# A change to a kernel

A Trainium2 kernel in Tile. Each change is traced through the code before it is run; then its result is given, and at the end why.

## The inputs

From the reference program:

~~~python
kernel_name = 'mk_recurrent_d1_jaxref_r4_bd9711'
_drawn_inputs = setup_inputs
def setup_inputs(seed: int=0):
    np.random.seed(seed)
    _w = jnp.asarray
    def _L0_attn_setup():
        import jax, jax.numpy as jnp
        import numpy as np
        BH = 32
        BW = 32
        key = jax.random.key(seed)
        k1, k2, k3, k4 = jax.random.split(key, 4)
        B, S, K, N = (2, 512, 1024, 1024)
        data = jax.random.normal(k1, (B, S, K), dtype=jnp.float32)
        weight = jax.random.normal(k2, (N, K), dtype=jnp.float32) * 0.02
        bias = jax.random.normal(k3, (N,), dtype=jnp.float32) * 0.02
        Nb, Kb = (N // BH, K // BW)
        block_on = jax.random.uniform(k4, (Nb, Kb)) < 0.3
        mask = jnp.repeat(jnp.repeat(block_on, BH, axis=0), BW, axis=1).astype(jnp.int32)
        return {'data': data, 'mask': mask, 'weight': weight, 'bias': bias}
    _L0_attn_in = _L0_attn_setup()
    def _L0_ffn_setup():
        import jax, jax.numpy as jnp
        import numpy as np
        import math
        B, S, IN, OUT = (4, 512, 1024, 1024)
        E, R, K = (8, 64, 128)
        SCALE = 64.0 / 64.0
        MULTIPLIER = 1.0
        key = jax.random.key(seed)
        ks = jax.random.split(key, 6)
        return {'x': jax.random.normal(ks[0], (B, S, IN), jnp.float32), 'W_org': jax.random.normal(ks[1], (OUT, IN), jnp.float32) * 0.02, 'lora_down': jax.random.normal(ks[2], (E, IN, R), jnp.float32) * 0.02, 'lora_up': jax.random.normal(ks[3], (E, R, OUT), jnp.float32) * 0.02, 'lora_keys': jax.random.normal(ks[4], (E, K), jnp.float32), 'Wq': jax.random.normal(ks[5], (K, IN), jnp.float32) * 0.02}
    _L0_ffn_in = _L0_ffn_setup()
    _d = {'L0_attn_data': _L0_attn_in['data'], 'L0_attn_mask': _L0_attn_in['mask'], 'L0_attn_weight': _L0_attn_in['weight'], 'L0_attn_bias': _L0_attn_in['bias'], 'L0_ffn_W_org': _L0_ffn_in['W_org'], 'L0_ffn_lora_down': _L0_ffn_in['lora_down'], 'L0_ffn_lora_up': _L0_ffn_in['lora_up'], 'L0_ffn_lora_keys': _L0_ffn_in['lora_keys'], 'L0_ffn_Wq': _L0_ffn_in['Wq']}
    _x0 = _d['L0_attn_data']
    _d['L0_attn_data'] = jax.random.normal(jax.random.fold_in(jax.random.key(seed), 1), (2, 1024, 1024), dtype=_x0.dtype)
    del _x0
    return _d
def setup_inputs(seed=0):
    import zlib
    import numpy as np
    out = dict(_drawn_inputs(seed))
    spreads = {}
    factors = {'L0_attn_bias': 8.0,
     'L0_ffn_lora_down': 8.0,
     'L0_ffn_lora_up': 8.0,
     'L0_ffn_lora_keys': 8.0,
     'L0_ffn_Wq': 8.0}
    for name, (base, spread) in spreads.items():
        noise = np.random.default_rng([zlib.crc32(name.encode()), seed]).standard_normal(out[name].shape)
        drawn = base * np.exp(spread * noise) if base else spread * noise
        out[name] = jnp.asarray(drawn.astype(out[name].dtype))
    for name, factor in factors.items():
        out[name] = (out[name] * factor).astype(out[name].dtype)
    return out
~~~

## The kernel

This version passes the check below. Lines that stand in the diff are not repeated here, as marked.

~~~python
import math
from contextlib import ExitStack
import concourse.bass as bass
import concourse.tile as tile
from concourse import mybir
from concourse._compat import with_exitstack
from concourse.masks import make_identity
F32 = mybir.dt.float32
F32R = mybir.dt.float32r
BF16 = mybir.dt.bfloat16
I32 = mybir.dt.int32
AF = mybir.ActivationFunctionType
ALU = mybir.AluOpType
AX = mybir.AxisListType
P = 128
B = 2
S = 1024
D = 1024
NKT = D // P
NH = 512
NQ = 256
# ... lines 22 to 27 stand in the diff
    tc: tile.TileContext,
    x: bass.AP,
    xT: bass.AP,
    mask: bass.AP,
    wT: bass.AP,
    bias: bass.AP,
    worgT: bass.AP,
    down: bass.AP,
    up: bass.AP,
    keysT: bass.AP,
    wqT: bass.AP,
    out: bass.AP,
):
    nc = tc.nc
    cpool = ctx.enter_context(tc.tile_pool(name="const", bufs=1))
    wpool = ctx.enter_context(tc.tile_pool(name="wslot", bufs=2))
    xpool = ctx.enter_context(tc.tile_pool(name="xg", bufs=2))
    cupool = ctx.enter_context(tc.tile_pool(name="cu", bufs=1))
    stash_p = ctx.enter_context(tc.tile_pool(name="stash", bufs=8))
    nat = ctx.enter_context(tc.tile_pool(name="nat", bufs=3))
    stage = ctx.enter_context(tc.tile_pool(name="stage", bufs=2))
    small = ctx.enter_context(tc.tile_pool(name="small", bufs=2))
    ps_acc = ctx.enter_context(tc.tile_pool(name="ps_acc", bufs=4, space=bass.MemoryType.PSUM))
    ps_w = ctx.enter_context(tc.tile_pool(name="ps_w", bufs=2, space=bass.MemoryType.PSUM))
    ps_s = ctx.enter_context(tc.tile_pool(name="ps_s", bufs=2, space=bass.MemoryType.PSUM))
    ident = cpool.tile([P, P], F32, name="ident")
    make_identity(nc, ident)
    ones_r = cpool.tile([P, P], F32R, name="ones_r")
    nc.vector.memset(ones_r.bitcast(F32), 1.0)
    inv_s = cpool.tile([P, 1], F32, name="inv_s")
    nc.vector.memset(inv_s, 1.0 / S)
    mhalf = cpool.tile([P, 1], F32, name="mhalf")
    nc.vector.memset(mhalf, -0.5)
    ebase = cpool.tile([P, E_], F32, name="ebase")
    nc.vector.memset(ebase, math.e)
    expand = cpool.tile([P, NKT * P], BF16, name="expand")
    nc.vector.memset(expand, 1.0)
    ex4 = expand.rearrange("p (kb i) -> p kb i", i=32)
    nc.gpsimd.affine_select(
        out=ex4, in_=ex4, compare_op=ALU.is_ge, fill=0.0, base=0,
        pattern=[[-4, 32], [0, 32]], channel_multiplier=1,
    )
    nc.gpsimd.affine_select(
        out=ex4, in_=ex4, compare_op=ALU.is_ge, fill=0.0, base=3,
        pattern=[[4, 32], [0, 32]], channel_multiplier=-1,
    )
    pick4 = cpool.tile([P, 4], F32, name="pick4")
    nc.vector.tensor_reduce(pick4, ident.rearrange("p (a j) -> p j a", j=4), AX.X, ALU.add)
    keys_sb = cpool.tile([P, E_], F32, name="keys_sb")
    bias_bc = cpool.tile([P, D], F32, name="bias_bc")
    wq_sb = cpool.tile([P, NKT, P], F32, name="wq_sb")
    m_sb = cpool.tile([P, NKT, 32], F32, name="m_sb")
    rstd = cpool.tile([P, B * TPB], F32, name="rstd")
# ... lines 81 to 193 stand in the diff
                mp[:, kt, :], lhsT=expand[:, kt * P : (kt + 1) * P],
# ... lines 195 to 200 stand in the diff
        st = stage.tile([P, NH], F32, name="ws", tag="st", bufs=6)
        nc.sync.dma_start(st, wT[kt * P : (kt + 1) * P, h * NH : (h + 1) * NH])
        nc.vector.tensor_tensor(
            st.rearrange("p (b i) -> p b i", i=32),
            st.rearrange("p (b i) -> p b i", i=32),
            m_sb[:, kt, 16 * h : 16 * (h + 1)].unsqueeze(2).to_broadcast([P, 16, 32]),
            ALU.mult,
        )
# ... lines 209 to 271 stand in the diff
        for c in range(4):
            st = stage.tile([P, NH], F32, name="us", tag="st", bufs=6)
            nc.sync.dma_start(st, up[c * P : (c + 1) * P, h * NH : (h + 1) * NH])
            s = csel[b][:, c : c + 1]
            hi = t[:, c, 0, :]
            nc.scalar.activation(hi, st, AF.Copy, scale=s)
            nc.vector.scalar_tensor_tensor(
# ... lines 279 to 314 stand in the diff
            nc.vector.tensor_tensor(o, ps, bias_bc[:, c0 : c0 + n], ALU.add)
        else:
            t = b * TPB + i
            nc.vector.scalar_tensor_tensor(
                o, ps, rstd[:, t : t + 1], bias_bc[:, c0 : c0 + n], ALU.mult, ALU.add
            )
# ... lines 321 to 425 stand in the diff
    a = {k: np.asarray(v) for k, v in inputs.items()}
    x = a["L0_attn_data"].reshape(B * S, D)
    mask = a["L0_attn_mask"].reshape(8, 4, 32, 32, 32).transpose(0, 3, 1, 2, 4).reshape(8, P, D)
    down = (
        a["L0_ffn_lora_down"].transpose(0, 2, 1).reshape(4, P, NKT, P).transpose(2, 1, 0, 3)
    )
    return {
        "x": x,
        "xT": x.T,
        "mask": mask,
        "wT": a["L0_attn_weight"].T,
        "bias": a["L0_attn_bias"],
        "worgT": a["L0_ffn_W_org"].T,
        "down": down,
        "up": a["L0_ffn_lora_up"].reshape(E_ * R_, D),
        "keysT": a["L0_ffn_lora_keys"].T,
        "wqT": a["L0_ffn_Wq"].T,
    }
def kernel(**inputs):
    import numpy as np
    import concourse.bacc as bacc
    from concourse.bass_utils import run_bass_kernel_spmd
    nc = bacc.Bacc("TRN2", target_bir_lowering=False, num_devices=1, dynamic_dma_scratch_size=SCRATCH)
    arrays, args = {}, []
    laid = _layout(inputs)
    for name in _ORDER:
        v = np.ascontiguousarray(laid[name])
        arrays[f"in_{name}_dram"] = v
        args.append(
            nc.dram_tensor(f"in_{name}_dram", v.shape, mybir.dt.from_np(v.dtype), kind="ExternalInput").ap()
        )
    args.append(nc.dram_tensor("out_0_dram", (B * S, D), F32, kind="ExternalOutput").ap())
    with tile.TileContext(nc, schedule_with_timeline_sim=True) as tc:
        kernel_body(tc, *args)
    r = run_bass_kernel_spmd(nc, [arrays], core_ids=[0])
    return r.results[0]["out_0_dram"].reshape(B, S, D)
SCRATCH = 1024
~~~

## The check

Each version is built for the chip and then run in the instruction-level simulator with its race detector on. The run must end, and the outputs must be finite and agree with the reference within bounds. A version can fail by a data race, a semaphore race, a deadlock, NaN or inf, wrong values, a read of memory that it has not written, or a refusal by the build. The simulator fills memory that was never written with NaN and refuses most reads of bytes that still belong to an earlier tile. Tile gives a tile its slot at its first write; tiles of one tag take their slots in the order in which the code first writes them, while other ready work may be reordered; a deadlock over slots is found when the kernel is built.

## Change 1, to the kernel above

~~~diff
--- before.py
+++ after.py
@@ -22,6 +22,7 @@
 TPB = S // P
 E_, R_, KQ = 8, 64, 128
 EPS = 1e-5
+NWARM = 13
 @with_exitstack
 def kernel_body(
     ctx: ExitStack,
@@ -81,113 +82,90 @@
     acc = [cpool.tile([P, D], F32, name=f"acc{b}", tag="acc") for b in range(B)]
     xg = {}
     negm = {}
-    def stats(t, xn):
-        st = small.tile([P, 2, 6], F32, name="st", bufs=3)
-        for h in range(2):
-            nc.vector.bn_stats(st[:, h, :], xn[:, h * NH : (h + 1) * NH])
+    stat = {}
+    def bn(t, xn, h):
+        if t not in stat:
+            stat[t] = small.tile([P, 2, 6], F32, name="st", bufs=4)
+        nc.vector.bn_stats(stat[t][:, h, :], xn[:, h * NH : (h + 1) * NH])
+    def rstd_of(t):
         mv = small.tile([P, 2], F32, name="mv", bufs=10)
-        nc.vector.bn_aggr(mv, st)
+        nc.vector.bn_aggr(mv, stat[t])
         ve = small.tile([P, 1], F32, name="ve", bufs=3)
-        nc.gpsimd.tensor_scalar(ve, mv[:, 1:2], EPS, None, ALU.add)
-        r = rstd[:, t : t + 1]
-        nc.gpsimd.tensor_tensor(r, ve, mhalf, ALU.pow)
+        nc.vector.tensor_scalar(ve, mv[:, 1:2], EPS, None, ALU.add)
+        nc.gpsimd.tensor_tensor(rstd[:, t : t + 1], ve, mhalf, ALU.pow)
+        negm[t] = mv[:, 0:1]
+    def shift_of(t):
         mr = small.tile([P, 1], F32, name="mr", bufs=3)
-        nc.gpsimd.tensor_scalar(mr, mv[:, 0:1], r, -1.0, ALU.mult, ALU.mult)
-        return mv[:, 0:1], mr
-    def normed(b, i, src, dst):
-        t = b * TPB + i
-        mean, mr = stats(t, src)
-        negm[t] = mean
-        nc.scalar.activation(dst, src, AF.Identity, bias=mr, scale=rstd[:, t : t + 1])
+        nc.vector.tensor_scalar(mr, negm[t], rstd[:, t : t + 1], -1.0, ALU.mult, ALU.mult)
+        stat[t] = mr
+    def norm(t, src, dst):
+        nc.scalar.activation(dst, src, AF.Identity, bias=stat[t], scale=rstd[:, t : t + 1])
     def nat_tile(b, i):
         t = b * TPB + i
         xn = nat.tile([P, D], F32, name="xnat", tag="nat")
         nc.sync.dma_start(xn, x[t * P : (t + 1) * P, :])
+        bn(t, xn, 0)
+        bn(t, xn, 1)
+        rstd_of(t)
+        shift_of(t)
         if i == 0:
-            normed(b, i, xn, acc[b])
+            norm(t, xn, acc[b])
         else:
-            normed(b, i, xn, xn)
+            norm(t, xn, xn)
             nc.vector.tensor_tensor(acc[b], acc[b], xn, ALU.add)
     def group(b, g):
         if (b, g) not in xg:
             xg[(b, g)] = xpool.tile([P, NKT, 2, NH], F32R, name="xgrp", tag="xg")
         return xg[(b, g)]
-    def tok_direct(b, i, xn):
-        t = b * TPB + i
-        for h in range(2):
-            nc.sync.dma_start(xn[:, h * NH : (h + 1) * NH], x[t * P : (t + 1) * P, h * NH : (h + 1) * NH])
-        normed(b, i, xn, xn)
-        g, j = divmod(i, 4)
+    turned = {}
+    def turn(key, src_cols):
+        pool, tag = ((ps_s, "ps_s"), (ps_w, "psw"))[len(turned) % 2]
+        pt = pool.tile([P, 4, P], F32, name="pt", tag=tag)
+        for k in range(4):
+            nc.tensor.transpose(pt[:, k, :], src_cols(k), ident)
+        turned[key] = pt
+    mean_ps = {}
+    def spread_means(b, g):
+        dh = stage.tile([P, 4, P], F32R, name="dh", tag="st", bufs=6)
+        dl = stage.tile([P, 4, P], F32R, name="dl", tag="st", bufs=6)
+        for j in range(4):
+            m = negm[b * TPB + 4 * g + j]
+            nc.vector.tensor_scalar(dh[:, j, :], ident, m, None, ALU.mult)
+            nc.vector.scalar_tensor_tensor(
+                dl[:, j, :], ident, m, dh[:, j, :].bitcast(F32), ALU.mult, ALU.subtract
+            )
+        ps = ps_s.tile([P, NH], F32, name="mean_ps", tag="ps_s")
+        nc.tensor.matmul(ps, lhsT=ones_r, rhs=dh.rearrange("p j t -> p (j t)"), start=True, stop=False)
+        nc.tensor.matmul(ps, lhsT=ones_r, rhs=dl.rearrange("p j t -> p (j t)"), start=False, stop=True)
+        mean_ps[(b, g)] = ps
+    def xprep(b, g, kt):
         dst = group(b, g)
-        cols = slice(j * P, (j + 1) * P)
-        for h in range(2):
-            pool, tag = ((ps_s, "ps_s"), (ps_w, "psw"))[h]
-            pt = pool.tile([P, 4, P], F32, name="pt", tag=tag)
-            for k in range(4):
-                kt = 4 * h + k
-                nc.tensor.transpose(pt[:, k, :], xn[:, kt * P : (kt + 1) * P], ident)
-            hi = dst[:, 4 * h : 4 * h + 4, 0, cols]
-            nc.scalar.copy(hi, pt)
-            nc.vector.tensor_tensor(dst[:, 4 * h : 4 * h + 4, 1, cols], pt, hi.bitcast(F32), ALU.subtract)
-    def turn_group(b, g, xs, sums):
-        dst = group(b, g)
-        for kt in range(NKT):
-            pool, tag = ((ps_s, "ps_s"), (ps_w, "psw"))[kt % 2]
-            pt = pool.tile([P, NH], F32, name="pt", tag=tag)
-            for j in range(4):
-                nc.tensor.transpose(pt[:, j * P : (j + 1) * P], xs[:, j, kt * P : (kt + 1) * P], ident)
-            hi = dst[:, kt, 0, :]
-            nc.scalar.activation(hi, pt, AF.Copy, accum_out=sums[:, kt : kt + 1])
-            nc.vector.tensor_tensor(dst[:, kt, 1, :], pt, hi.bitcast(F32), ALU.subtract)
-    mean_ps = {}
-    def mean_row(b, g):
-        mean_ps[(b, g)] = ps_s.tile([P, NH], F32, name="mean_ps", tag="ps_s")
-    def mean_tile(b, i):
-        t = b * TPB + i
-        g, j = divmod(i, 4)
-        dh = small.tile([P, P], F32R, name="dh")
-        dl = small.tile([P, P], F32R, name="dl")
-        nc.vector.tensor_scalar(dh, ident, negm[t], None, ALU.mult)
+        t0 = b * S + g * NH
+        st = stage.tile([P, NH], F32, name="xt", tag="st", bufs=6)
+        nc.sync.dma_start(st, xT[kt * P : (kt + 1) * P, t0 : t0 + NH])
+        nc.vector.tensor_tensor(st, st, mean_ps[(b, g)], ALU.subtract)
+        hi = dst[:, kt, 0, :]
+        nc.scalar.copy(hi, st)
+        nc.vector.tensor_tensor(dst[:, kt, 1, :], st, hi.bitcast(F32), ALU.subtract)
+    msum = {}
+    spread = {}
+    def mask_sum(qr, c, mt, eng):
+        if c == 0:
+            msum[qr] = small.tile([P, 2], F32, name="s2")
+        o = msum[qr][:, c : c + 1]
+        if eng is nc.scalar:
+            nc.scalar.activation(mt.bitcast(F32), mt, AF.Copy, accum_out=o)
+        else:
+            nc.vector.tensor_reduce(o, mt, AX.X, ALU.add)
+    def mask_spread(qr):
+        r4 = small.tile([P, 2, 4], BF16, name="r4")
         nc.vector.scalar_tensor_tensor(
-            dl, ident, negm[t], dh.bitcast(F32), ALU.mult, ALU.subtract
+            r4, msum[qr].unsqueeze(2).to_broadcast([P, 2, 4]), 0.0,
+            pick4.unsqueeze(1).to_broadcast([P, 2, 4]), ALU.is_gt, ALU.mult,
         )
-        o = mean_ps[(b, g)][:, j * P : (j + 1) * P]
-        nc.tensor.matmul(o, lhsT=ones_r, rhs=dh, start=True, stop=False)
-        nc.tensor.matmul(o, lhsT=ones_r, rhs=dl, start=False, stop=True)
-    def xprep(b, g, off, ntok):
-        dst = group(b, g)
-        nk = NH // ntok
-        t0 = b * S + g * NH + off
-        for k0 in range(0, NKT, nk):
-            st = stage.tile([P, nk, ntok], F32, name="xt", tag="st", bufs=6)
-            nc.sync.dma_start(
-                st,
-                xT[k0 * P : (k0 + nk) * P, t0 : t0 + ntok].rearrange(
-                    "(k p) t -> p k t", p=P
-                ),
-            )
-            mb = mean_ps[(b, g)][:, off : off + ntok].unsqueeze(1).to_broadcast([P, nk, ntok])
-            nc.vector.tensor_tensor(st, st, mb, ALU.subtract)
-            hi = dst[:, k0 : k0 + nk, 0, off : off + ntok]
-            nc.scalar.copy(hi, st)
-            nc.vector.tensor_tensor(
-                dst[:, k0 : k0 + nk, 1, off : off + ntok], st, hi.bitcast(F32), ALU.subtract
-            )
-    def mask_quarter(qr, hold=None):
-        s2 = small.tile([P, 2], F32, name="s2")
-        for c in range(2):
-            mt = hold[:, c, :] if hold is not None else nat.tile([P, D], I32, name="mt", tag="nat")
-            nc.sync.dma_start(mt, mask[2 * qr + c])
-            nc.scalar.activation(mt.bitcast(F32), mt, AF.Copy, accum_out=s2[:, c : c + 1])
-        on = small.tile([P, 2], F32, name="on")
-        nc.vector.tensor_scalar(on, s2, 0.0, None, ALU.is_gt)
-        r4 = small.tile([P, 2, 4], BF16, name="r4")
-        nc.vector.tensor_tensor(
-            r4,
-            on.unsqueeze(2).to_broadcast([P, 2, 4]),
-            pick4.unsqueeze(1).to_broadcast([P, 2, 4]),
-            ALU.mult,
-        )
+        spread[qr] = r4
+    def mask_apply(qr):
+        r4 = spread[qr]
         mp = ps_s.tile([P, NKT, 8], F32, name="mp", tag="ps_s")
         for kt in range(NKT):
             nc.tensor.matmul(
@@ -195,6 +173,13 @@
                 rhs=r4.rearrange("p a b -> p (a b)"), start=True, stop=True,
             )
         nc.vector.tensor_copy(m_sb[:, :, 8 * qr : 8 * (qr + 1)], mp)
+    def mask_part(qr, c):
+        mt = nat.tile([P, D], I32, name="mt", tag="nat")
+        nc.sync.dma_start(mt, mask[2 * qr + c])
+        mask_sum(qr, c, mt, nc.vector)
+        if c == 1:
+            mask_spread(qr)
+            mask_apply(qr)
     def new_slot():
         return wpool.tile([P, NKT, 2, NH], F32R, name="slot", tag="w")
     def s_chunk(dst, h, kt):
@@ -209,63 +194,53 @@
         hi = dst[:, kt, 0, :]
         nc.scalar.copy(hi, st)
         nc.vector.tensor_tensor(dst[:, kt, 1, :], st, hi.bitcast(F32), ALU.subtract)
-    def s_quarter(dst, qr, hold):
-        c0 = qr * NQ
-        cols = slice(c0 % NH, c0 % NH + NQ)
-        for k0 in range(0, NKT, 4):
-            nc.sync.dma_start(
-                hold[:, k0 : k0 + 4, :],
-                wT[k0 * P : (k0 + 4) * P, c0 : c0 + NQ].rearrange("(k p) n -> p k n", p=P),
-            )
-        for k0 in range(0, NKT, 2):
-            st = hold[:, k0 : k0 + 2, :]
-            for kt in range(k0, k0 + 2):
-                v = hold[:, kt, :].rearrange("p (b i) -> p b i", i=32)
-                eng = nc.gpsimd if qr == 1 or kt % 2 else nc.vector
-                eng.tensor_tensor(
-                    v, v, m_sb[:, kt, 8 * qr : 8 * (qr + 1)].unsqueeze(2).to_broadcast([P, 8, 32]), ALU.mult
-                )
-            hi = dst[:, k0 : k0 + 2, 0, cols]
-            nc.scalar.copy(hi, st)
-            nc.vector.tensor_tensor(dst[:, k0 : k0 + 2, 1, cols], st, hi.bitcast(F32), ALU.subtract)
     csel = {}
     def coeffs(b, sums=None):
-        mp = ps_s.tile([P, NKT], F32, name="mxp", tag="ps_s")
-        for kt in range(NKT):
-            nc.tensor.matmul(
-                mp[:, kt : kt + 1], lhsT=acc[b][:, kt * P : (kt + 1) * P], rhs=inv_s, start=True, stop=True
-            )
-        ms = small.tile([P, NKT], F32, name="ms")
-        if sums is None:
-            nc.vector.tensor_copy(ms, mp)
-        else:
-            nc.vector.scalar_tensor_tensor(ms, sums, 1.0 / S, mp, ALU.mult, ALU.add)
-        qp = ps_s.tile([P, 1], F32, name="qp", tag="ps_s")
-        for kt in range(NKT):
-            nc.tensor.matmul(
-                qp, lhsT=wq_sb[:, kt, :], rhs=ms[:, kt : kt + 1], start=kt == 0, stop=kt == NKT - 1
-            )
-        qb = small.tile([P, P], F32, name="qb", bufs=1)
-        nc.vector.tensor_copy(qb, qp.to_broadcast([P, P]))
-        sp = ps_s.tile([P, E_], F32, name="sp", tag="ps_s")
-        nc.tensor.matmul(sp, lhsT=qb, rhs=keys_sb, start=True, stop=True)
-        sc = small.tile([P, E_], F32, name="sc")
-        nc.vector.tensor_scalar(sc, sp, 1.0 / math.sqrt(KQ), None, ALU.mult)
-        mx = small.tile([P, 1], F32, name="mx")
-        nc.vector.tensor_reduce(mx, sc, AX.X, ALU.max)
-        nc.vector.tensor_scalar(sc, sc, mx, None, ALU.subtract)
-        ex = small.tile([P, E_], F32, name="ex")
-        nc.gpsimd.tensor_tensor(ex, ebase, sc, ALU.pow)
-        sm = small.tile([P, 1], F32, name="sm")
-        nc.vector.tensor_reduce(sm, ex, AX.X, ALU.add)
-        rs = small.tile([P, 1], F32, name="rs")
-        nc.vector.reciprocal(rs, sm)
-        nc.vector.tensor_scalar(ex, ex, rs, None, ALU.mult)
-        c = small.tile([P, 4], F32, name="c")
-        e2 = ex.rearrange("p (j two) -> p two j", two=2)
-        nc.vector.tensor_copy(c[0:64, :], e2[0:64, 0, :])
-        nc.vector.tensor_copy(c[64:128, :], e2[64:128, 1, :])
-        csel[b] = c
+        def mean():
+            mp = ps_s.tile([P, NKT], F32, name="mxp", tag="ps_s")
+            for kt in range(NKT):
+                nc.tensor.matmul(
+                    mp[:, kt : kt + 1], lhsT=acc[b][:, kt * P : (kt + 1) * P], rhs=inv_s, start=True, stop=True
+                )
+            ms = small.tile([P, NKT], F32, name="ms")
+            if sums is None:
+                nc.vector.tensor_copy(ms, mp)
+            else:
+                nc.vector.scalar_tensor_tensor(ms, sums, 1.0 / S, mp, ALU.mult, ALU.add)
+            csel[b] = ms
+        def query():
+            qp = ps_s.tile([P, 1], F32, name="qp", tag="ps_s")
+            for kt in range(NKT):
+                nc.tensor.matmul(
+                    qp, lhsT=wq_sb[:, kt, :], rhs=csel[b][:, kt : kt + 1], start=kt == 0, stop=kt == NKT - 1
+                )
+            qb = small.tile([P, P], F32, name="qb", bufs=1)
+            nc.vector.tensor_copy(qb, qp.to_broadcast([P, P]))
+            csel[b] = qb
+        def scores():
+            sp = ps_s.tile([P, E_], F32, name="sp", tag="ps_s")
+            nc.tensor.matmul(sp, lhsT=csel[b], rhs=keys_sb, start=True, stop=True)
+            sc = small.tile([P, E_], F32, name="sc")
+            nc.vector.tensor_scalar(sc, sp, 1.0 / math.sqrt(KQ), None, ALU.mult)
+            mx = small.tile([P, 1], F32, name="mx")
+            nc.vector.tensor_reduce(mx, sc, AX.X, ALU.max)
+            nc.vector.tensor_scalar(sc, sc, mx, None, ALU.subtract)
+            ex = small.tile([P, E_], F32, name="ex")
+            nc.gpsimd.tensor_tensor(ex, ebase, sc, ALU.pow)
+            csel[b] = ex
+        def soft():
+            ex = csel[b]
+            sm = small.tile([P, 1], F32, name="sm")
+            nc.vector.tensor_reduce(sm, ex, AX.X, ALU.add)
+            rs = small.tile([P, 1], F32, name="rs")
+            nc.vector.reciprocal(rs, sm)
+            c = small.tile([P, 4], F32, name="c")
+            e2 = ex.rearrange("p (j two) -> p two j", two=2)
+            for h in range(2):
+                q = slice(64 * h, 64 * (h + 1))
+                nc.vector.tensor_scalar(c[q, :], e2[q, h, :], rs[q, :], None, ALU.mult)
+            csel[b] = c
+        return mean, query, scores, soft
     cu = {}
     def scale_up(b, h):
         t = cupool.tile([P, 4, 2, NH], F32R, name="cut", tag="cu")
@@ -279,36 +254,48 @@
                 t[:, c, 1, :], st, s, hi.bitcast(F32), ALU.mult, ALU.subtract
             )
         cu[(b, h)] = t
-    def y_chunk(dst, b, h, kt):
+    staged = {}
+    def y_prep(b, h, kt):
         ds = stage.tile([P, 4, P], F32, name="ds", tag="st", bufs=6)
         nc.sync.dma_start(ds, down[kt])
+        ws = stage.tile([P, NH], F32, name="wo", tag="st", bufs=6)
+        nc.sync.dma_start(ws, worgT[kt * P : (kt + 1) * P, h * NH : (h + 1) * NH])
         dhi = stage.tile([P, 4, P], F32R, name="dhi", bufs=2)
         dlo = stage.tile([P, 4, P], F32R, name="dlo", bufs=2)
         nc.scalar.copy(dhi, ds)
         nc.vector.tensor_tensor(dlo, ds, dhi.bitcast(F32), ALU.subtract)
-        ws = stage.tile([P, NH], F32, name="wo", tag="st", bufs=6)
-        nc.sync.dma_start(ws, worgT[kt * P : (kt + 1) * P, h * NH : (h + 1) * NH])
+        staged[(b, h, kt)] = dhi, dlo, ws
+    def y_mul(b, h, kt):
+        dhi, dlo, ws = staged[(b, h, kt)]
         u = cu[(b, h)]
         ps = ps_w.tile([P, NH], F32, name="psw", tag="psw")
         for c in range(4):
             nc.tensor.matmul(ps, lhsT=dhi[:, c, :], rhs=u[:, c, 0, :], start=c == 0, stop=False)
             nc.tensor.matmul(ps, lhsT=dhi[:, c, :], rhs=u[:, c, 1, :], start=False, stop=False)
             nc.tensor.matmul(ps, lhsT=dlo[:, c, :], rhs=u[:, c, 0, :], start=False, stop=c == 3)
+        staged[(b, h, kt)] = ps, ws
+    def y_fin(dst, b, h, kt):
+        ps, ws = staged.pop((b, h, kt))
         nc.vector.tensor_tensor(ws, ws, ps, ALU.add)
         hi = dst[:, kt, 0, :]
         nc.scalar.copy(hi, ws)
         nc.vector.tensor_tensor(dst[:, kt, 1, :], ws, hi.bitcast(F32), ALU.subtract)
     stash = {}
-    def gemm(b, i, w, c0=0, n=NH):
+    def open_gemm(b, i, w, c0=0, n=NH):
         ps = ps_acc.tile([P, NH], F32, name="acc_ps", tag="acc_ps")[:, :n]
         g, j = divmod(i, 4)
         xs = xg[(b, g)]
         cols = slice(j * P, (j + 1) * P)
         wc = slice(c0, c0 + n)
-        for kt in range(NKT):
-            nc.tensor.matmul(ps, lhsT=xs[:, kt, 0, cols], rhs=w[:, kt, 0, wc], start=kt == 0, stop=False)
-            nc.tensor.matmul(ps, lhsT=xs[:, kt, 0, cols], rhs=w[:, kt, 1, wc], start=False, stop=False)
-            nc.tensor.matmul(ps, lhsT=xs[:, kt, 1, cols], rhs=w[:, kt, 0, wc], start=False, stop=kt == NKT - 1)
+        def part(k0, k1):
+            for kt in range(k0, k1):
+                nc.tensor.matmul(ps, lhsT=xs[:, kt, 0, cols], rhs=w[:, kt, 0, wc], start=kt == 0, stop=False)
+                nc.tensor.matmul(ps, lhsT=xs[:, kt, 0, cols], rhs=w[:, kt, 1, wc], start=False, stop=False)
+                nc.tensor.matmul(ps, lhsT=xs[:, kt, 1, cols], rhs=w[:, kt, 0, wc], start=False, stop=kt == NKT - 1)
+        return ps, part
+    def gemm(b, i, w, c0=0, n=NH):
+        ps, part = open_gemm(b, i, w, c0, n)
+        part(0, NKT)
         return ps
     def s_evac(o, ps, b, i, c0, n):
         if b == 0:
@@ -321,105 +308,349 @@
     def y_evac(o, ps, b, i):
         t = b * TPB + i
         nc.scalar.activation(o, ps, AF.Silu, scale=1.0 if b == 0 else rstd[:, t : t + 1])
-    def quarter_tile(b, h, i, w, qr):
+    def quarter_evac(i, qr, ps):
         if qr == 0:
-            stash[(b, h, i)] = stash_p.tile([P, NH], F32, name="stash", tag="stash")
+            stash[(0, 0, i)] = stash_p.tile([P, NH], F32, name="stash", tag="stash")
         c0 = qr * NQ
-        s_evac(stash[(b, h, i)][:, c0 : c0 + NQ], gemm(b, i, w, c0, NQ), b, i, h * NH + c0, NQ)
-    def phase_tile(kind, b, h, i, w, final):
-        t = b * TPB + i
-        if final:
-            res = stage.tile([P, NH], F32, name="res", tag="res", bufs=2)
-            nc.sync.dma_start(res, x[t * P : (t + 1) * P, h * NH : (h + 1) * NH])
-        ps = gemm(b, i, w)
-        if final:
-            mine = stage.tile([P, NH], F32, name="mine", tag="g", bufs=2)
-        else:
-            mine = stash_p.tile([P, NH], F32, name="stash", tag="stash")
+        s_evac(stash[(0, 0, i)][:, c0 : c0 + NQ], ps, 0, i, c0, NQ)
+    def tile_evac(kind, b, h, i, ps):
+        mine = stash_p.tile([P, NH], F32, name="stash", tag="stash")
         if kind == "s":
             s_evac(mine, ps, b, i, h * NH, NH)
         else:
             y_evac(mine, ps, b, i)
-        if not final:
-            stash[(b, h, i)] = mine
-            return
+        stash[(b, h, i)] = mine
+    def final_evac(kind, b, h, i, ps, res):
+        t = b * TPB + i
+        mine = stage.tile([P, NH], F32, name="mine", tag="g", bufs=2)
+        if kind == "s":
+            s_evac(mine, ps, b, i, h * NH, NH)
+        else:
+            y_evac(mine, ps, b, i)
         nc.vector.tensor_tensor(mine, mine, stash[(b, h, i)], ALU.mult)
         nc.vector.tensor_tensor(res, res, mine, ALU.add)
         nc.sync.dma_start(out[t * P : (t + 1) * P, h * NH : (h + 1) * NH], res)
-    def phase(kind, b, h, w, final, before):
+    pending = []
+    def flush():
+        while pending:
+            pending.pop(0)()
+    def phase(kind, b, h, w, final, jobs):
         for i in range(TPB):
-            for job in before.get(i, []):
+            t = b * TPB + i
+            if final:
+                res = stage.tile([P, NH], F32, name="res", tag="res", bufs=3)
+                nc.sync.dma_start(res, x[t * P : (t + 1) * P, h * NH : (h + 1) * NH])
+            flush()
+            ps = gemm(b, i, w)
+            if final:
+                pending.append(J(final_evac, kind, b, h, i, ps, res))
+            else:
+                pending.append(J(tile_evac, kind, b, h, i, ps))
+            for job in jobs(i):
                 job()
-            phase_tile(kind, b, h, i, w, final)
     J = lambda f, *a: (lambda: f(*a))
     s0 = new_slot()
     ramp = wpool.tile([P, 4, 2, D], F32, name="ramp", tag="w")
     mh = [ramp[:, q, :, :].bitcast(I32) for q in range(2)]
     wh = [ramp[:, 2 + q, :, :].rearrange("p a (k n) -> p (a k) n", n=NQ) for q in range(2)]
     xlate = cupool.tile([P, 4, D], F32, name="xlate", tag="cu")
-    xearly = [acc[0]] + [None] * 3
+    xr = [acc[0]] + [nat.tile([P, D], F32, name="xnat", tag="nat") for _ in range(3)]
+    xr += [xlate[:, j, :] for j in range(4)]
     sums = small.tile([P, NKT], F32, name="sums", bufs=1)
-    def early(i):
-        if i > 0:
-            xearly[i] = nat.tile([P, D], F32, name="xnat", tag="nat")
-        tok_direct(0, i, xearly[i])
-    early(0)
-    mask_quarter(0, mh[0])
-    s_quarter(s0, 0, wh[0])
-    early(1)
-    early(2)
-    nc.sync.dma_start(bias_bc, bias.partition_broadcast(P))
-    quarter_tile(0, 0, 0, s0, 0)
-    early(3)
-    quarter_tile(0, 0, 1, s0, 0)
-    mask_quarter(1, mh[1])
-    s_quarter(s0, 1, wh[1])
-    quarter_tile(0, 0, 2, s0, 0)
-    quarter_tile(0, 0, 3, s0, 0)
-    for j in range(4):
-        nc.sync.dma_start(xlate[:, j, :], x[(4 + j) * P : (5 + j) * P, :])
-        normed(0, 4 + j, xlate[:, j, :], xlate[:, j, :])
-        quarter_tile(0, 0, j, s0, 1)
-    nc.sync.dma_start(wq_sb, wqT.rearrange("(k p) q -> p k q", p=P))
-    nc.sync.dma_start(keys_sb, keysT)
-    turn_group(0, 1, xlate, sums)
-    for i in range(1, 4):
-        nc.vector.tensor_tensor(acc[0], acc[0], xearly[i], ALU.add)
-    y00 = new_slot()
-    coeffs(0, sums)
-    scale_up(0, 0)
-    for i in range(4, TPB):
-        phase_tile("s", 0, 0, i, s0, False)
-        y_chunk(y00, 0, 0, 2 * i - 8)
-        y_chunk(y00, 0, 0, 2 * i - 7)
-    y01 = new_slot()
-    jobs = {i: [J(y_chunk, y01, 0, 1, i)] for i in range(TPB)}
-    jobs[0].insert(0, J(scale_up, 0, 1))
-    jobs[1].append(J(mask_quarter, 2))
-    jobs[3].append(J(mask_quarter, 3))
-    phase("y", 0, 0, y00, True, jobs)
-    s1 = new_slot()
-    jobs = {i: [J(s_chunk, s1, 1, i), J(nat_tile, 1, i)] for i in range(TPB)}
-    phase("y", 0, 1, y01, False, jobs)
-    y11 = new_slot()
-    jobs = {i: [J(y_chunk, y11, 1, 1, i)] for i in range(TPB)}
-    jobs[0] = [J(coeffs, 1), J(scale_up, 1, 1)] + jobs[0]
-    def means(b, g):
-        mean_row(b, g)
-        for j in range(4):
-            mean_tile(b, 4 * g + j)
-    jobs[4] += [J(means, 1, 0), J(xprep, 1, 0, 0, NH)]
-    phase("s", 0, 1, s1, True, jobs)
-    jobs = {0: [J(means, 1, 1), J(xprep, 1, 1, 0, NH)]}
-    phase("s", 1, 1, s1, False, jobs)
-    y10 = new_slot()
-    jobs = {i: [J(y_chunk, y10, 1, 0, i)] for i in range(TPB)}
-    jobs[0].insert(0, J(scale_up, 1, 0))
-    phase("y", 1, 1, y11, True, jobs)
-    s0 = new_slot()
-    jobs = {i: [J(s_chunk, s0, 0, i)] for i in range(TPB)}
-    phase("y", 1, 0, y10, False, jobs)
-    phase("s", 1, 0, s0, True, {})
+    g0 = group(0, 0)
+    g1 = group(0, 1)
+    def x_load(i, parts=1):
+        n = D // parts
+        for h in range(parts):
+            nc.sync.dma_start(xr[i][:, h * n : (h + 1) * n], x[i * P : (i + 1) * P, h * n : (h + 1) * n])
+    def mask_load(q):
+        for c in range(2):
+            nc.sync.dma_start(mh[q][:, c, :], mask[2 * q + c])
+    def w_load(q, k0):
+        nc.sync.dma_start(
+            wh[q][:, k0 : k0 + 4, :],
+            wT[k0 * P : (k0 + 4) * P, q * NQ : (q + 1) * NQ].rearrange("(k p) n -> p k n", p=P),
+        )
+    def w_mul(q, kt, eng):
+        v = wh[q][:, kt, :].rearrange("p (b i) -> p b i", i=32)
+        eng.tensor_tensor(
+            v, v, m_sb[:, kt, 8 * q : 8 * (q + 1)].unsqueeze(2).to_broadcast([P, 8, 32]), ALU.mult
+        )
+    def w_hi(q, k0):
+        nc.scalar.copy(s0[:, k0 : k0 + 2, 0, q * NQ : (q + 1) * NQ], wh[q][:, k0 : k0 + 2, :])
+    def w_lo(q, k0):
+        c = slice(q * NQ, (q + 1) * NQ)
+        nc.vector.tensor_tensor(
+            s0[:, k0 : k0 + 2, 1, c], wh[q][:, k0 : k0 + 2, :], s0[:, k0 : k0 + 2, 0, c].bitcast(F32), ALU.subtract
+        )
+    def x_turn(i, h):
+        turn((i, h), lambda k: xr[i][:, (4 * h + k) * P : (4 * h + k + 1) * P])
+    def x_hi(i, h):
+        nc.scalar.copy(g0[:, 4 * h : 4 * h + 4, 0, i * P : (i + 1) * P], turned[(i, h)])
+    def x_lo(i, h):
+        c = slice(i * P, (i + 1) * P)
+        nc.vector.tensor_tensor(
+            g0[:, 4 * h : 4 * h + 4, 1, c], turned[(i, h)], g0[:, 4 * h : 4 * h + 4, 0, c].bitcast(F32), ALU.subtract
+        )
+    def x_stats(i):
+        bn(i, xr[i], 0)
+        bn(i, xr[i], 1)
+        rstd_of(i)
+    def x_norm(i, parts=1):
+        n = D // parts
+        for h in range(parts):
+            v = xr[i][:, h * n : (h + 1) * n]
+            nc.scalar.activation(v, v, AF.Identity, bias=stat[i], scale=rstd[:, i : i + 1])
+    def late_turn(kt):
+        turn(kt, lambda j: xlate[:, j, kt * P : (kt + 1) * P])
+    def late_split(kt):
+        pt = turned[kt].rearrange("p j t -> p (j t)")
+        hi = g1[:, kt, 0, :]
+        nc.scalar.activation(hi, pt, AF.Copy, accum_out=sums[:, kt : kt + 1])
+        nc.vector.tensor_tensor(g1[:, kt, 1, :], pt, hi.bitcast(F32), ALU.subtract)
+    def add_acc(i):
+        nc.vector.tensor_tensor(acc[0], acc[0], xr[i], ALU.add)
+    with tc.manual_schedule(engines={mybir.EngineType.PE, mybir.EngineType.DVE, mybir.EngineType.Activation, mybir.EngineType.Pool}):
+        x_load(0, 2)
+        mask_load(0)
+        x_load(1)
+        w_load(0, 0)
+        w_load(0, 4)
+        x_load(2)
+        x_load(3)
+        mask_load(1)
+        w_load(1, 0)
+        w_load(1, 4)
+        nc.sync.dma_start(bias_bc, bias.partition_broadcast(P))
+        for i in range(4, 8):
+            x_load(i)
+        nc.sync.dma_start(wq_sb, wqT.rearrange("(k p) q -> p k q", p=P))
+        nc.sync.dma_start(keys_sb, keysT)
+        warm = ps_acc.tile([P, 4, P], F32, name="warm", tag="acc_ps")
+        for _ in range(NWARM):
+            nc.tensor.matmul(warm, lhsT=ones_r, rhs=ones_r.unsqueeze(1).to_broadcast([P, 4, P]), start=True, stop=True)
+        x_stats(0)
+        shift_of(0)
+        mask_sum(0, 0, mh[0][:, 0, :], nc.vector)
+        x_norm(0, 2)
+        x_turn(0, 0)
+        x_turn(0, 1)
+        mask_sum(0, 1, mh[0][:, 1, :], nc.vector)
+        x_hi(0, 0)
+        x_hi(0, 1)
+        mask_spread(0)
+        x_lo(0, 0)
+        mask_apply(0)
+        for _ in range(NWARM):
+            nc.tensor.matmul(warm, lhsT=ones_r, rhs=ones_r.unsqueeze(1).to_broadcast([P, 4, P]), start=True, stop=True)
+        x_stats(1)
+        w_mul(0, 0, nc.vector)
+        w_mul(0, 1, nc.vector)
+        shift_of(1)
+        w_mul(0, 2, nc.vector)
+        w_mul(0, 3, nc.vector)
+        for kt in range(4, 8):
+            w_mul(0, kt, nc.gpsimd)
+        x_norm(1)
+        w_hi(0, 0)
+        x_turn(1, 0)
+        x_turn(1, 1)
+        w_hi(0, 2)
+        x_lo(0, 1)
+        w_lo(0, 0)
+        w_lo(0, 2)
+        x_hi(1, 0)
+        w_hi(0, 4)
+        x_hi(1, 1)
+        w_hi(0, 6)
+        x_stats(2)
+        p0, t0 = open_gemm(0, 0, s0, 0, NQ)
+        p1, t1 = open_gemm(0, 1, s0, 0, NQ)
+        t0(0, 4)
+        w_lo(0, 4)
+        shift_of(2)
+        x_norm(2)
+        x_lo(1, 0)
+        t0(4, 6)
+        t1(0, 4)
+        w_lo(0, 6)
+        x_lo(1, 1)
+        mask_sum(1, 0, mh[1][:, 0, :], nc.scalar)
+        t0(6, 8)
+        x_turn(2, 0)
+        x_turn(2, 1)
+        x_hi(2, 0)
+        x_hi(2, 1)
+        t1(4, 8)
+        x_stats(3)
+        x_lo(2, 0)
+        shift_of(3)
+        x_lo(2, 1)
+        mask_sum(1, 1, mh[1][:, 1, :], nc.scalar)
+        x_norm(3)
+        mask_spread(1)
+        mask_apply(1)
+        x_turn(3, 0)
+        x_turn(3, 1)
+        p2, t2 = open_gemm(0, 2, s0, 0, NQ)
+        t2(0, 8)
+        for kt in range(8):
+            w_mul(1, kt, nc.vector if kt < 4 else nc.gpsimd)
+        x_hi(3, 0)
+        x_hi(3, 1)
+        x_lo(3, 0)
+        x_lo(3, 1)
+        w_hi(1, 0)
+        w_lo(1, 0)
+        quarter_evac(0, 0, p0)
+        p3, t3 = open_gemm(0, 3, s0, 0, NQ)
+        t3(0, 8)
+        quarter_evac(1, 0, p1)
+        for k0 in range(2, 8, 2):
+            w_hi(1, k0)
+            w_lo(1, k0)
+        x_stats(4)
+        quarter_evac(2, 0, p2)
+        q0, u0 = open_gemm(0, 0, s0, NQ, NQ)
+        u0(0, 8)
+        bn(5, xr[5], 0)
+        shift_of(4)
+        x_norm(4)
+        bn(5, xr[5], 1)
+        rstd_of(5)
+        quarter_evac(3, 0, p3)
+        q1, u1 = open_gemm(0, 1, s0, NQ, NQ)
+        u1(0, 8)
+        bn(6, xr[6], 0)
+        shift_of(5)
+        x_norm(5)
+        bn(6, xr[6], 1)
+        rstd_of(6)
+        bn(7, xr[7], 0)
+        shift_of(6)
+        x_norm(6)
+        bn(7, xr[7], 1)
+        rstd_of(7)
+        quarter_evac(0, 1, q0)
+        shift_of(7)
+        x_norm(7)
+        add_acc(1)
+        add_acc(2)
+        quarter_evac(1, 1, q1)
+        add_acc(3)
+        q2, u2 = open_gemm(0, 2, s0, NQ, NQ)
+        u2(0, 8)
+        for kt in range(4):
+            late_turn(kt)
+        q3, u3 = open_gemm(0, 3, s0, NQ, NQ)
+        for kt in range(4):
+            late_split(kt)
+            u3(2 * kt, 2 * kt + 2)
+            late_turn(4 + kt)
+        quarter_evac(2, 1, q2)
+        late_split(4)
+        late_split(5)
+        quarter_evac(3, 1, q3)
+        late_split(6)
+        late_split(7)
+        mean, query, scores, soft = coeffs(0, sums)
+        y00 = new_slot()
+        y_prep(0, 0, 0)
+        q4, u4 = open_gemm(0, 4, s0)
+        u4(0, 2)
+        mean()
+        u4(2, 4)
+        query()
+        u4(4, 6)
+        scores()
+        u4(6, 8)
+        q5, u5 = open_gemm(0, 5, s0)
+        soft()
+        u5(0, 8)
+        scale_up(0, 0)
+        y_prep(0, 0, 1)
+        tile_evac("s", 0, 0, 4, q4)
+        y_mul(0, 0, 0)
+        y_mul(0, 0, 1)
+        tile_evac("s", 0, 0, 5, q5)
+        y_fin(y00, 0, 0, 0)
+        y_prep(0, 0, 2)
+        y_mul(0, 0, 2)
+        q6, u6 = open_gemm(0, 6, s0)
+        u6(0, 8)
+        y_fin(y00, 0, 0, 1)
+        y_prep(0, 0, 3)
+        y_mul(0, 0, 3)
+        y_fin(y00, 0, 0, 2)
+        y_prep(0, 0, 4)
+        y_mul(0, 0, 4)
+        y_fin(y00, 0, 0, 3)
+        tile_evac("s", 0, 0, 6, q6)
+        y_prep(0, 0, 5)
+        y_mul(0, 0, 5)
+        y_fin(y00, 0, 0, 4)
+        y_prep(0, 0, 6)
+        y_mul(0, 0, 6)
+        y_fin(y00, 0, 0, 5)
+        y_prep(0, 0, 7)
+        y_mul(0, 0, 7)
+        y_fin(y00, 0, 0, 6)
+        q7, u7 = open_gemm(0, 7, s0)
+        u7(0, 8)
+        y_fin(y00, 0, 0, 7)
+        pending.append(J(tile_evac, "s", 0, 0, 7, q7))
+        def mix_jobs(dst, b, h, i):
+            if i == 0:
+                y_prep(b, h, 0)
+            if i + 1 < NKT:
+                y_prep(b, h, i + 1)
+            y_mul(b, h, i)
+            pending.insert(0, J(y_fin, dst, b, h, i))
+        y01 = new_slot()
+        def jobs_b(i):
+            if i == 0:
+                yield J(scale_up, 0, 1)
+            yield J(mix_jobs, y01, 0, 1, i)
+            if 1 <= i <= 4:
+                yield J(mask_part, 2 + (i - 1) // 2, (i - 1) % 2)
+            if i >= 5:
+                yield J(nat_tile, 1, i - 5)
+        phase("y", 0, 0, y00, True, jobs_b)
+        s1 = new_slot()
+        def jobs_c(i):
+            yield J(s_chunk, s1, 1, i)
+            if i < 5:
+                yield J(nat_tile, 1, 3 + i)
+            if i == 6:
+                for step in coeffs(1):
+                    yield step
+            if i == 7:
+                yield J(scale_up, 1, 1)
+        phase("y", 0, 1, y01, False, jobs_c)
+        y11 = new_slot()
+        def jobs_d(i):
+            yield J(mix_jobs, y11, 1, 1, i)
+            if i == 3:
+                yield J(spread_means, 1, 0)
+            if i >= 4:
+                yield J(xprep, 1, 0, 2 * i - 8)
+                yield J(xprep, 1, 0, 2 * i - 7)
+        phase("s", 0, 1, s1, True, jobs_d)
+        def jobs_e(i):
+            if i == 0:
+                yield J(spread_means, 1, 1)
+            if i < 4:
+                yield J(xprep, 1, 1, 2 * i)
+                yield J(xprep, 1, 1, 2 * i + 1)
+            if i == 6:
+                yield J(scale_up, 1, 0)
+        phase("s", 1, 1, s1, False, jobs_e)
+        y10 = new_slot()
+        phase("y", 1, 1, y11, True, lambda i: [J(mix_jobs, y10, 1, 0, i)])
+        s0 = new_slot()
+        phase("y", 1, 0, y10, False, lambda i: [J(s_chunk, s0, 0, i)])
+        phase("s", 1, 0, s0, True, lambda i: [])
+        flush()
 _ORDER = ["x", "xT", "mask", "wT", "bias", "worgT", "down", "up", "keysT", "wqT"]
 def _layout(inputs):
     import numpy as np
~~~

### Trace

1. The hunks in order.
 - `NWARM = 13` is new.
 - Statistics split into `bn`, `rstd_of`, `shift_of`, `norm` (small tags st x4, mv x10, mr x3).
 - `turn` alternates PSUM tags ps_s and psw. `spread_means` uses dh/dl in stage tag "st". `xprep` goes one kt at a time.
 - The mask path becomes `mask_sum`/`mask_spread`/`mask_apply`/`mask_part`.
 - `s_quarter` is gone. `coeffs` returns four closures.
 - `y_chunk` becomes `y_prep`/`y_mul`/`y_fin`, and `open_gemm` gives partial gemms.
 - Evacuations are deferred in `pending`; res goes to 3 bufs.
 - The whole driver sits inside `tc.manual_schedule` for PE, DVE, Activation and Pool.

2. Statistics. `bn` creates `stat[t]` once and writes both halves. `rstd_of` reads it, then `shift_of` rebinds `stat[t] = mr`. Is a norm ever issued with the bn tile as its bias? Each `x_norm(i)` for 0..7 stands after `shift_of(i)`, and `nat_tile` calls them in order. mv has 10 buffers, while batch 1 keeps 8 means until `spread_means(1, 0)`, so every mean finds a free slot.

3. Masks. The vector `tensor_reduce` reads I32 and writes an F32 column; the row sums of 0/1 are at most 1024, exact in fp32. Both columns of `msum[0]` are written before `mask_spread(0)`; for quarter 1, columns 0 and 1 come from the two scalar sums. The fused `is_gt` then `mult` equals the removed pair. `mask_apply(0)` precedes every `w_mul(0, ...)`, and `mask_apply(1)` every `w_mul(1, ...)`. Quarters 2 and 3 come from jobs_b i=1..4, before `s_chunk(s1, 1, ...)`.

4. New operands. `warm` is [128,4,128] F32, 2048 bytes, one bank; its moving operand repeats ones_r with step 0, 512 columns. Nothing reads it. `soft` multiplies partitions 0-63 and 64-127, with `c[q]`, `e2[q,h]` and `rs[q]` starting on the same partition, so the quadrants agree. `x_lo`, `late_split`, `y_fin` and `xprep` each have one PSUM tensor input.

5. With the engines in code order, a tile whose first write needs a later release could deadlock. PSUM ps_s (2):
 - Its sequence is pt(0,0), mp0, pt(1,0), pt(2,0), mp1, pt(3,0), late 0, 2, 4, 6, then mxp, qp, sp.
 - pt(1,0) needs pt(0,0) free: `x_lo(0, 0)` is earlier. pt(2,0) takes mp0's slot.
 - mp1 needs pt(1,0) free: `x_lo(1, 0)` is earlier. pt(3,0) needs `x_lo(2, 0)`, also earlier.
 - late 4 follows `late_split(0)`, late 6 follows `late_split(2)`, and mxp follows `late_split(4)`.

6. PSUM psw (2): pt(0,1) and pt(1,1) coexist. pt(2,1) needs `x_lo(0, 1)`, which stands after x_turn(1,1) but before x_turn(2,1). pt(3,1) needs `x_lo(1, 1)`, earlier. late 5 and 7 follow splits 1 and 3. y_mul 0 and 1 hold both slots; `y_fin(y00, 0, 0, 0)` precedes y_mul 2, fin 1 precedes mul 3, and fin 5 precedes mul 7. In a phase, `y_fin(i)` runs in the flush at i+1, before mul i+1.

7. acc_ps (4): warm, p0, p1, p2 fill it. p3 takes warm's slot after its last matmul. q0 needs `quarter_evac(0, 0, p0)`, which precedes u0. q1 needs p1's evacuation, q2 needs p2's or p3's, and q3 is opened after q0 and q1 are evacuated. q4 to q7 never have more than three alive. No cycle in this tag.

8. Is any operand of the early partial gemms read before its write? `t0(0, 4)` needs s0 kt 0..3: w_hi/w_lo(0,0) and (0,2) are above it. `t0(4, 6)` follows `w_hi(0, 4)` and `w_lo(0, 4)`. `t1(0, 4)` follows `x_lo(1, 0)`. `t0(6, 8)` follows `w_lo(0, 6)`. `t1(4, 8)` follows `x_lo(1, 1)`. `t2` follows `x_lo(2, 1)`, `t3` follows `x_lo(3, 1)`, and `u0` follows the loop `for k0 in range(2, 8, 2)`. u4 follows `late_split(7)`. Each group has kt 0 with start=True, in its own bank; t0 and t1 interleave in different banks. The Trainium skill's PSUM page says a start matmul clears only its own 2 KiB bank, so neither loses its partial sum.

9. Stage tags. "st" (6): an interior trip holds ws(i), ws(i+1) and a passing ds. Phase (s,0,1) at i=3 adds dh and dl, giving four or five. `scale_up` tiles are released by their own two readers. dhi/dlo (2): y_prep k needs y_mul k-2, and this holds, with y_mul 0 before `y_prep(0, 0, 2)`. res (3): res(i+1) is loaded while res(i) waits in pending. nat (3): xr[1..3] are freed by `add_acc(3)` before mask_part.

10. Large slots. "w" (2): y00 replaces ramp, whose last reader is w_lo(1,6). y01 is first written in the flush at i=1, after u7 read s0. s1 waits on y00's gemm 7; y11 follows y01, y10 follows s1, and the last s0 follows y11. `y_fin(..., 7)` is flushed at i=0 before `gemm`, so the new weights are complete. "cu" (1): xlate ends at late_turn(7), before `scale_up(0, 0)`; scale_up(1,1) follows y_mul(0,1,7), and scale_up(1,0) follows y_mul(1,1,7). "xg" (2): group (1,0) is written from i=4 of phase (s,0,1), after gemms 0..3. Group (1,1) is written in the next phase at i=0..3, before gemm 4. "acc" (1): acc[1] is first written in phase (y,0,0), after `mean()`. stash (8): each final evacuation frees one before the next phase's evacuation of equal index.

11. Values. `spread_means` gives hi+lo of the same mean in 512 columns. `mean` uses acc[0] for tokens 0-3, all three `add_acc` earlier, plus `sums/S`. `late_turn` places token block j at column block j. `soft` scales by `rs` as the removed line did.

12. Space. Per partition: const 16640, w 65536, xg 65536, cu 16384, stash 16384, nat 12288, stage 30720, small about 1888; the sum is 225376 bytes. The extra res buffer, +2048, cancels dh/dl leaving small, -2048; st +64 cancels "on" -64. 224 KiB is 229376, less SCRATCH 1024 = 228352, so it fits.

13. Weighing. No fault was found. The riskiest new accesses are the ordered PSUM reuses, such as x_turn(2,1) over pt(0,1), closed by `x_lo(0, 1)` standing above it. The remaining doubt is how `manual_schedule` treats the unlisted sync DMA queue; the code order itself is a valid order with every release before the claim that needs it. The forecast is a pass.

Verdict before the run: it passes the check (chance of passing: 82 in 100).

### Result

The version passed the check.

## Why change 1 passed

A near version read memory that it had not written, or went out of bounds:

~~~text
RuntimeError: Attempt to read data for sbuf tensor slot_1004 (id: 118) accessed memory that's potentially conflicting with
  - slot_114 (line 184, id: 20)
~~~

From that version to this one:

~~~diff
--- before.py
+++ after.py
@@ -341,6 +341,6 @@
                 res = stage.tile([P, NH], F32, name="res", tag="res", bufs=3)
                 nc.sync.dma_start(res, x[t * P : (t + 1) * P, h * NH : (h + 1) * NH])
+            flush()
             ps = gemm(b, i, w)
-            flush()
             if final:
                 pending.append(J(final_evac, kind, b, h, i, ps, res))
~~~

The handover most easily broken is the one between phases. `mix_jobs` does not finish its chunk: `pending.insert(0, J(y_fin, dst, b, h, i))` defers the writes of `dst[:, kt, 0, :]` and `dst[:, kt, 1, :]`. After trip 7 of `phase("y", 0, 0, y00, True, jobs_b)`, `y_fin` for kt 7 of `y01` is still pending. The next phase's trip 0 calls `gemm(b, i, w)` with `w = y01`, which reads kt 0 to 7. In the passing version `flush()` stands before that call, so kt 7 is written in code before it is read.

In the near version `flush()` stood after `gemm`, so the first gemm on `y01` was traced ahead of the writes of kt 7. Those bytes had last belonged to an earlier tile of tag "w". The message fits: a read of `slot_1004` hits bytes of `slot_114`, both named `slot`, the name `new_slot` gives. Likely they are `y01` and the first `s0`; the message does not name the pair. `phase("y", 0, 0, y00, ...)` was not exposed, since `y_fin(y00, 0, 0, 7)` is called directly before it. The deciding rule comes from the check: most reads of bytes that still belong to an earlier tile are refused, as this matmul's was. Moving a tile's write behind its reader in code leaves the reader nothing to depend on.

On a chip. No chip run of this version is shown, and a pass in the simulator leaves that open.

The trace in hindsight. The forecast was right. Step 10 decided it: `y_fin(..., 7)` "is flushed at i=0 before `gemm`", exactly the line that the near version moved.

Step 12 is false in "const 16640": with each tile padded to 32 bytes, the const pool is 16608, so "the sum is 225376 bytes" should be 225344. It still fits under 228352.

Step 13 named the PSUM reuse at `x_turn(2,1)` as riskiest, while the near version broke on the pending write that step 10 had closed. Its open doubt, how `manual_schedule` treats the unlisted sync DMA queue, is settled by the pass for this build and the simulator only.

To carry over. When a change defers a tile's last write into a pending list, check at each phase boundary that the list is flushed before the first reader of the whole tile, not only within the steady loop.
